# A change to a kernel

A Trainium2 kernel in Tile for eight cores. Each change is traced through the code before it is run; then its result is given, and at the end why.

## The inputs

From the reference program:

~~~python
kernel_name = 'mk_macaron_d1_jaxref_r8_8198d4'
~~~

The reference program's inputs, by name, type and shape, before any split over the cores:

~~~text
L0_attn_x: bfloat16 [2, 1024, 256]
L0_attn_Wq: bfloat16 [256, 256]
L0_attn_bq: bfloat16 [256]
L0_attn_Wk: bfloat16 [256, 64]
L0_attn_bk: bfloat16 [64]
L0_attn_Wv: bfloat16 [256, 64]
L0_attn_bv: bfloat16 [64]
L0_attn_Wo: bfloat16 [256, 256]
L0_attn_bo: bfloat16 [256]
L0_ffn_w_gate: bfloat16 [256, 1024]
L0_ffn_w_up: bfloat16 [256, 1024]
L0_ffn_w_down: bfloat16 [1024, 256]
~~~

## The kernel

This version passes the check below. Parts that the changes do not touch are left out, as marked.

~~~python
from contextlib import ExitStack
import numpy as np
import ml_dtypes
import concourse.bass as bass
from concourse import mybir
BF = mybir.dt.bfloat16
F32 = mybir.dt.float32
U16 = mybir.dt.uint16
ALU = mybir.AluOpType
AF = mybir.ActivationFunctionType
SCALE = float(1.0 / np.sqrt(8.0))
BIG = 1.0e30
def input_shard_spec():
    return {}
def _tables():
    bf = ml_dtypes.bfloat16
    row = np.arange(128)
    d = row % 8
    inv = 1.0 / 10000.0 ** (np.arange(0, 8, 2, dtype=np.float64) / 8)
    pos = 8 * np.arange(128)[None, :] + np.arange(8)[:, None]
    ang = (pos[:, None, :] * inv[d // 2][None, :, None]).astype(np.float32)
    sign = np.where(d % 2 == 0, -1.0, 1.0)[None, :, None]
# ... lines 23 to 44 left out
    def __init__(self, pool):
        self.pool, self.tile = pool, None
class Plan:
    def __init__(self, given=False):
        self.given = given
        self.ops, self.last_w, self.readers = [], {}, {}
    def op(self, eng, dur, fn, r=(), w=(), prio=0, acq=(), rel=(), lat=None, mode=None):
        i = len(self.ops)
        pred = set()
        for k in r:
            if k in self.last_w or not self.given:
                pred.add(self.last_w[k])
            self.readers.setdefault(k, []).append(i)
        for k in w:
            if k in self.last_w:
                pred.add(self.last_w[k])
            pred.update(self.readers.pop(k, ()))
            self.last_w[k] = i
        pred.discard(i)
        if lat is None:
            lat = {"LD": 0, "PE": 210, "DVE": 130, "ACT": 200, "POOL": 150}[eng]
        self.ops.append((eng, dur, fn, pred, prio, acq, rel, lat, mode, ",".join(w)))
        return i
    def run(self, pools, t0, fill=None):
        ops, n = self.ops, len(self.ops)
        succ = [[] for _ in ops]
# ... lines 71 to 82 left out
        while ready:
# ... lines 84 to 99 left out
            for e, c in per.items():
                first = min(x[0] for x in c)
                pick = min((x for x in c if x[0] <= first + 20), key=lambda x: (x[1], x[2]))
                end = pick[0] + ops[pick[2]][1] - 40
                urgent = [x for x in c if x[1] + 0.4 <= pick[1] and x[0] < end]
                if urgent and not (e == "ACT" and ops[pick[2]][1] > 600):
                    pick = min(urgent, key=lambda x: (x[1], x[0], x[2]))
                if best is None or pick[0] < best[0]:
                    best = pick
            start, _, i = best
            eng, dur, fn, _, _, acq, rel, lat, mode, lab = ops[i]
            if eng == "PE" and fill is not None:
                fill(start - free["PE"], banks, start)
            if eng == "PE":
                if mode[0] != last_mode:
                    dur = dur + 109
                last_mode = mode[0]
            end = start + dur
            free[eng] = end
# ... lines 119 to 129 left out
            for j in succ[i]:
                npred[j] -= 1
                rt[j] = max(rt[j], end + (0 if eng == ops[j][0] == "PE" else lat))
                if npred[j] == 0:
                    ready[j] = rt[j]
        assert done == n
        return end_all
def kernel(tc, ins, outs):
# ... lines 138 to 144 left out
    with ExitStack() as es:
# ... lines 146 to 149 left out
        def sb(name, shape, dt=BF):
            if name not in made:
                made[name] = cst.tile(shape, dt, name=name)
            return made[name]
        pools = {
            "S": [psum.tile([128, 2, 512], F32, name=f"s{i}") for i in range(2)],
            "O": [psum.tile([128, 512], F32, name=f"o{i}") for i in range(2)],
            "M": [psum.tile([128, 512], F32, name=f"m{i}") for i in range(2)],
            "P": [sb(f"pr{i}", [128, 2, 512]) for i in range(8)],
# ... lines 159 to 163 left out
        const = sb("const", [128, 1204])
        ident, b_mask, sel = const[:, 0:128], const[:, 128:144], const[:, 144:180]
        g_mask = const[:, 180:1204].rearrange("p (g n) -> p g n", g=8)
        wq, wkv = sb("wq", [128, 3, 256]), sb("wkv", [128, 3, 128])
# ... lines 168 to 173 left out
        def half_load(eng, t, n, h):
            eng.dma_start(out=t[:, :, 512 * h : 512 * h + 512], in_=wsrc[n][:, :, 512 * h : 512 * h + 512])
        def x_load(g):
            for b in range(2):
                nc.sync.dma_start(out=x_bf[g][64 * b : 64 * b + 64], in_=xv[g, bass.ds(sp_pid, 1), b, :, :])
        ones = sb("ones", [128, 128])
        nc.vector.memset(ones[:], 1.0)
        ident2, nident = sb("ident2", [128, 128]), sb("nident", [128, 128])
        zeros = sb("zeros", [128, 32])
# ... lines 183 to 185 left out
        v32 = [sb(f"v32_{n}", [128, 4, 8, 32]) for n in range(4)]
        for n, t in enumerate(v32):
            (nc.vector if n < 2 else nc.gpsimd).memset(t[:], 1.0)
        half_load(nc.scalar, wg, "gate", 0)
        half_load(nc.scalar, wu, "up", 0)
        nc.scalar.activation(out=tiny[:, 1:2], in_=tiny[:, 0:1], func=AF.Silu)
        x_load(0)
        nc.sync.dma_start(out=const[:, 0:180], in_=const_d[:, 0:180])
        half_load(nc.sync, wg, "gate", 1)
        half_load(nc.sync, wu, "up", 1)
        x_load(1)
        nc.sync.dma_start(out=wd[:], in_=ins["L0_ffn_w_down"].rearrange("(h p j) c -> p h j c", h=2, j=4))
        nc.sync.dma_start(out=wkv[:, 0:2, 0:64], in_=ins["L0_attn_Wk"].rearrange("(k p) f -> p k f", p=128))
        nc.sync.dma_start(out=wkv[:, 0:2, 64:128], in_=ins["L0_attn_Wv"].rearrange("(k p) f -> p k f", p=128))
        nc.sync.dma_start(out=wq[:, 0:2, :], in_=ins["L0_attn_Wq"].rearrange("(k p) f -> p k f", p=128))
        row = lambda v: v.rearrange("(o f) -> o f", o=1)
        nc.gpsimd.memset(wkv[:, 2, :], 0.0)
        nc.gpsimd.memset(wq[:, 2, :], 0.0)
        nc.sync.dma_start(out=wkv[0:1, 2, 0:64], in_=row(ins["L0_attn_bk"]))
        nc.sync.dma_start(out=wkv[0:1, 2, 64:128], in_=row(ins["L0_attn_bv"]))
        nc.sync.dma_start(out=wq[0:1, 2, :], in_=row(ins["L0_attn_bq"]))
        nc.sync.dma_start(out=rope[:], in_=rope_d[bass.ds(sp_pid, 1), :, :].rearrange("o p (h s i) -> (o p) h s i", h=2, s=2))
        nc.sync.dma_start(out=a_mask[:], in_=a_d[bass.ds(sp_pid, 1), :, :].rearrange("o p f -> (o p) f"))
        nc.sync.dma_start(out=const[:, 180:1204], in_=const_d[:, 180:1204])
        nc.sync.dma_start(out=wo[:], in_=ins["L0_attn_Wo"].rearrange("(h p) c -> p h c", p=128))
        wgv = wg[:].rearrange("p k (h q j) -> p k h j q", h=2, j=4)
        wuv = wu[:].rearrange("p k (h q j) -> p k h j q", h=2, j=4)
        mhalf = sb("mhalf", [128, 1], F32)
        nc.gpsimd.memset(mhalf[:], -0.5)
        nc.gpsimd.dma_start(out=bo[:], in_=row(ins["L0_attn_bo"]).to_broadcast([128, 256]))
        wqp = sb("wqp", [128, 2, 3, 2, 128])
        wkk = sb("wkk", [128, 2, 3, 2, 64])
        kn = (128, 128)
        k_recv = [sb(f"k_recv{n}", [128, kn[n] // 16, 8, 16]) for n in range(2)]
        k_cols = lambda pc, c, rows: k_recv[pc // 2][rows, 4 * (pc % 2) + c].rearrange("p r i -> p (r i)")
        v_recv = [sb(f"v_recv{n}", [128, 4 * kn[n]]) for n in range(2)]
        o_recv = [sb(f"o_recv{n}", [128, 8, 256]) for n in range(2)]
        ok_recv, again = sb("ok_recv", [16, 8, 1], F32), sb("again", [128, 2, 8, 256])
        okt = sb("okt", [64, 4, 2, 32])
        x1b = [sb(f"x1b_{g}", [128, 256], F32) for g in range(2)]
        x2 = [sb(f"x2_{g}", [128, 256], F32) for g in range(2)]
        y = [sb(f"y_{g}", [128, 256]) for g in range(2)]
        q_pad = [sb(f"q_pad{n}", [128, 8, 2, 64]) for n in range(4)]
        cc = es.enter_context(
            tc.collective(
                replica_groups=[list(range(8))],
                shared_outs=[t[:] for t in (*k_recv, *v_recv, *o_recv, ok_recv, again)],
                sems=15,
            )
        )
        sems = list(cc.sems)
        P = Plan()
        def arrive(key, at):
            P.op("SP_" + key, 0, lambda: None, w=[key], lat=at)
        dve = lambda n, f=1.0: 67 + 1.042 * n * f
        act = lambda n: 51 + 0.833 * n
        def mm_cost(n_mm, cols):
            return n_mm * max(33, cols * 0.513)
        def setup_weights(prio):
            cp = lambda o, i: (lambda: nc.gpsimd.tensor_copy(out=o, in_=i))
            for u in range(2):
                P.op("POOL", 283, cp(wkk[:, 0, :, u, :], wkv[:, :, 0:64]), r=["wkv"], w=[f"wk0{u}"], prio=prio)
                for e in range(2):
                    P.op(
                        "POOL", 203,
                        cp(
                            wkk[:, 1, :, u, :].rearrange("p k (m e) -> p k m e", e=2)[:, :, :, 1 - e],
                            wkv[:, :, 0:64].rearrange("p k (m e) -> p k m e", e=2)[:, :, :, e],
                        ),
                        r=["wkv"], w=[f"wk1{u}{e}"], prio=prio,
                    )
            cp = lambda o, i: (lambda: nc.scalar.copy(out=o, in_=i))
# ... lines 258 to 270 left out
        def copy_on(eng, o, i):
            if eng == "ACT":
                nc.scalar.copy(out=o, in_=i)
            else:
                nc.vector.tensor_copy(out=o, in_=i)
        def layernorm(tag, x, xkey, lo, hi, prio, ceng, scale=1.0, xeng="DVE"):
            n = hi - lo
            st, mv = sb(f"st{tag}", [128, 6], F32), sb(f"mv{tag}", [128, 2], F32)
            rs, xl = sb(f"rs{tag}", [128, 1], F32), sb(f"xl{tag}", [128, 256])
            xt = sb(f"xt{tag}", [128, 2, n])
            m = Slot("M")
            P.op("DVE", dve(256), lambda: nc.vector.bn_stats(out=st[lo:hi], in_=x()), r=xkey, w=[f"st{tag}"], prio=prio)
            P.op("DVE", 75, lambda: nc.vector.bn_aggr(out=mv[lo:hi], in_=st[lo:hi]), r=[f"st{tag}"], w=[f"mv{tag}"], prio=prio)
            P.op(
                "POOL", 175,
                lambda: nc.gpsimd.tensor_scalar(
                    out=rs[lo:hi], in0=mv[lo:hi, 1:2], scalar1=scale * scale, scalar2=1e-5, op0=ALU.mult, op1=ALU.add
                ),
                r=[f"mv{tag}"], w=[f"ve{tag}"], prio=prio - 1, lat=95,
# ... lines 290 to 296 left out
            if xeng == "DVE":
                P.op(
                    "DVE", 360,
                    lambda: nc.vector.tensor_scalar(out=xl[lo:hi], in0=x(), scalar1=mv[lo:hi, 0:1], scalar2=None, op0=ALU.subtract),
                    r=[f"mv{tag}", *xkey], w=[f"xl{tag}"], prio=prio,
                )
            else:
                P.op(
                    "ACT", act(256),
                    lambda: nc.scalar.activation(out=xl[lo:hi], in_=x(), func=AF.Identity, bias=mv[lo:hi, 0:1], scale=-1.0),
                    r=[f"mv{tag}", *xkey], w=[f"xl{tag}"], prio=prio,
                )
            eye = ident if xeng == "DVE" else nident
            P.op(
                "DVE", dve(n, 0.5) + 10,
                lambda: nc.vector.tensor_scalar(
                    out=dg[lo:hi], in0=eye[lo:hi, lo:hi], scalar1=rs[lo:hi], scalar2=scale, op0=ALU.mult, op1=ALU.mult
                ),
                r=[f"rs{tag}", "const", *(["nident"] if xeng == "ACT" else [])], w=[f"dg{tag}"], prio=prio - 1,
            )
            def tr():
                for k in range(2):
                    nc.tensor.matmul(
                        m.tile[:, n * k : n * k + n], lhsT=xl[lo:hi, 128 * k : 128 * k + 128], rhs=dg[lo:hi],
                        start=(k == 0), stop=(k == 1), skip_group_check=True,
                    )
            P.op("PE", mm_cost(2, n), tr, r=[f"xl{tag}", f"dg{tag}"], w=[f"tp{tag}"], prio=prio, acq=[m], mode=f"t{n}")
            P.op(
                ceng, (act if ceng == "ACT" else dve)(2 * n),
                lambda: copy_on(ceng, xt[:].rearrange("p k n -> p (k n)"), m.tile[:, 0 : 2 * n]),
                r=[f"tp{tag}"], w=[f"xt{tag}"], prio=prio, rel=[m],
            )
            return xt
        def ffn(tag, x, xkey, yt, lo, hi, prio, silu=False, ceng="DVE", hs_eng=("POOL", "POOL"), act_after=(), where="M", gu_after=(), pool_min=(), prio_gu=None, prio_ln=None, twice=False, kept=None, cuts=1, xeng="DVE", prio_d=None):
            if twice:
                x_t, x = x, lambda: x_t[lo:hi, :]
# ... lines 333 to 336 left out
            slots = {}
            for half in range(2):
                hk = f"{tag}_{half}"
                h = sb(f"h{hk}", [128, 4, n])
                for un in range(npc):
                    uk = f"{hk}_{un}"
                    pool = "S" if where == "HH" else where[half % len(where)]
                    key = un if where == "HH" else (half, un)
                    m = slots.setdefault(key, Slot(pool))
                    n_b = half if where == "HH" else 0
                    bank = (lambda m=m: m.tile[:]) if pool != "S" else (lambda m=m, n_b=n_b: m.tile[:, n_b, :])
                    first, last = where != "HH" or half == 0, where != "HH" or half == 1
                    js = slice(2 * un, 2 * un + 2) if npc == 2 else slice(0, 4)
                    nj = js.stop - js.start
                    th = sb(f"th{uk}", [128, 256], F32)
                    def gu(bank=bank, js=js, nj=nj, half=half):
                        v = bank().rearrange("p (w j n) -> p w j n", w=2, j=nj)
                        for w, wv in enumerate((wgv, wuv)):
                            for j in range(js.start, js.stop):
                                for k in range(2):
                                    nc.tensor.matmul(
                                        v[:, w, j - js.start, :], lhsT=wv[:, k, half, j, :], rhs=xt[:, k, :],
                                        start=(w == 0 and j == js.start and k == 0), stop=(w == 1 and j == js.stop - 1 and k == 1),
                                        skip_group_check=True,
                                    )
                    P.op("PE", mm_cost(4 * nj, n), gu, r=[f"xt{tag}", f"wgu{half}", *gu_after], w=[f"gu{uk}"], prio=prio_gu or prio, acq=[m] if first else [], mode="f")
                    def a_fn(bank=bank, th=th):
                        if silu:
                            nc.scalar.activation(out=th[:], in_=bank()[:, 0:256], func=AF.Silu)
                        else:
                            nc.scalar.activation(out=th[:], in_=bank()[:, 0:256], func=AF.Tanh, scale=0.5)
                    P.op("ACT", act(256), a_fn, r=[f"gu{uk}", *act_after], w=[f"th{uk}"], prio=prio)
                    if not silu:
                        def s_fn(bank=bank, th=th):
                            nc.vector.scalar_tensor_tensor(
                                out=th[:], in0=th[:], scalar=1.0, in1=bank()[:, 0:256], op0=ALU.add, op1=ALU.mult
                            )
                        P.op("DVE", dve(256), s_fn, r=[f"gu{uk}"], w=[f"th{uk}"], prio=prio)
                    def h_fn(bank=bank, th=th, h=h, js=js):
                        nc.vector.tensor_tensor(
                            out=h[:, js, :].rearrange("p j n -> p (j n)"), in0=th[:], in1=bank()[:, 256:512], op=ALU.mult
                        )
# ... lines 379 to 384 left out
                def abs_fn(a=a, h=h):
                    nc.vector.tensor_scalar(
                        out=a[:].rearrange("p x e n -> p (x e n)").bitcast(U16), in0=h[:].rearrange("p j n -> p (j n)").bitcast(U16),
                        scalar1=0x7FFF, scalar2=None, op0=ALU.bitwise_and,
                    )
# ... lines 390 to 408 left out
                e = hs_eng[half]
                def hs_fn(h=h, mk=mk, half=half, e=e):
                    eng = nc.gpsimd if e == "POOL" else nc.vector
                    eng.tensor_tensor(out=hs[:, half], in0=mk[:], in1=h[:], op=ALU.mult)
                P.op(e, dve(4 * n, 0.5) if e == "DVE" else 60 + 2.1 * 4 * n, hs_fn, r=[f"mk{hk}", *hks], w=[f"hs{hk}"], prio=prio)
            for col, width in [(256 // cuts * k, 256 // cuts) for k in range(cuts)]:
                m = Slot("M")
                cols = slice(col, col + width)
                def down(half, m=m, cols=cols, width=width):
                    if twice and half == 0:
                        nc.tensor.matmul(m.tile[:, 0:256], lhsT=ident2[:], rhs=x_t[:], start=True, stop=False, skip_group_check=True)
                    for j in range(4):
                        nc.tensor.matmul(
                            m.tile[lo:hi, 0:width], lhsT=hs[:, half, j, :], rhs=wd[:, half, j, cols],
                            start=(half == 0 and j == 0 and not twice), stop=(half == 1 and j == 3), skip_group_check=True,
                        )
# ... lines 425 to 448 left out
        def project(n_p, y2, ykey, g, lo, hi, prio, ceng, teng, xeng, split):
# ... lines 450 to 474 left out
            for part, (c0, m) in enumerate(parts):
# ... lines 476 to 478 left out
                def kproj(mk_=mk_, m=m, toks=toks):
                    for s in range(2):
                        for k in (2, 0, 1):
                            nc.tensor.matmul(
                                mk_.tile[:, m * s : m * s + m], lhsT=wkk[:, s, k].rearrange("p u f -> p (u f)"),
                                rhs=xt[:, k, toks] if k < 2 else ones[:, 0:m], start=(s == 0 and k == 2), stop=(s == 1 and k == 1),
                                skip_group_check=True,
                            )
# ... lines 487 to 500 left out
                    "DVE", dve(m, 0.5), lambda rk=rk, kr=kr: nc.vector.tensor_tensor(out=kr[:], in0=rk[:, 0], in1=rk[:, 1], op=ALU.add),
# ... lines 502 to 505 left out
                def sendk(kr=kr, part=part, here=here, sem=sem):
                    info[part] = cc.remote_dma_broadcast_einops(
                        here, kr[:].rearrange("p (c i) -> p c i", i=16), remote_sem=sem, repeat="R p c i -> S p c R i"
                    )
# ... lines 510 to 515 left out
                def qproj(mq=mq, m=m, toks=toks):
                    for s in range(2):
                        for t in range(2):
                            for k in (2, 0, 1):
                                nc.tensor.matmul(
                                    mq.tile[:, m * (2 * s + t) : m * (2 * s + t) + m], lhsT=wqp[:, s, k, t, :],
                                    rhs=xt[:, k, toks] if k < 2 else ones[:, 0:m], start=(s == 0 and t == 0 and k == 2),
                                    stop=(s == 1 and t == 1 and k == 1), skip_group_check=True,
                                )
# ... lines 525 to 528 left out
                P.op(
                    "DVE", dve(4 * m),
                    lambda mq=mq, rq=rq, m=m: nc.vector.tensor_tensor(
                        out=rq[:].rearrange("p s t (b i) -> p s (t b) i", i=64),
                        in0=mq.tile[:, 0 : 4 * m].rearrange("p (s b i) -> p s b i", s=2, i=64),
                        in1=tab.rearrange("p s (b i) -> p s b i", b=1).to_broadcast([128, 2, m // 32, 64]), op=ALU.mult,
                    ),
                    r=[f"qp{key}", "rope"], w=[f"rq{key}"], prio=prio + 0.01 + more, rel=[mq],
                )
                P.op(
                    "DVE", dve(2 * m, 0.5), lambda rq=rq, qr=qr: nc.vector.tensor_tensor(out=qr[:], in0=rq[:, 0], in1=rq[:, 1], op=ALU.add),
                    r=[f"rq{key}"], w=[f"qr{key}"], prio=prio + 0.01 + more,
                )
                for pc in pieces[c0 // 64 : (c0 + m) // 64]:
                    b = pc % 2 - c0 // 64
                    qs = qr[:, :, 64 * b : 64 * b + 64]
                    P.op("LD", 0, lambda: None, r=[f"kv{key}"], w=[f"kt{pc}"], prio=0, lat=0)
                    def pad(eng, pc, qs, half):
                        gs = slice(4 * half, 4 * half + 4) if half is not None else slice(0, 8)
                        ng = gs.stop - gs.start
                        eng.tensor_tensor(
                            out=q_pad[pc][:, gs], in0=qs.rearrange("p (o t) n -> p o t n", o=1).to_broadcast([128, ng, 2, 64]),
                            in1=g_mask.rearrange("p g (t n) -> p g t n", t=2)[:, gs], op=ALU.mult,
                        )
                    if pc % 2 == 0:
                        for half in range(2):
                            P.op(
                                "DVE", dve(512, 0.5), lambda pc=pc, qs=qs, half=half, pad=pad: pad(nc.vector, pc, qs, half),
                                r=[f"qr{key}", "gmask"], w=[f"q{pc}{half}"], prio=prio + 0.01 + more,
                            )
                    else:
                        def late(after, engs, pc=pc, qs=qs, key=key, pad=pad):
                            for half, e in enumerate(engs):
                                P.op(
                                    e, 1080 if e == "POOL" else dve(512, 0.5),
                                    lambda half=half, e=e: pad(nc.gpsimd if e == "POOL" else nc.vector, pc, qs, half),
                                    r=[f"qr{key}", "gmask", *after], w=[f"q{pc}{half}"], prio=prio + (3 if e == "POOL" else 0.5),
                                )
                        late_q.append(late)
            mv_ = Slot("M")
            v_src = sb(f"v_src{tag}", [16, 4 * n])
            def vproj():
                v = mv_.tile[0:16, 0 : 4 * n].rearrange("p (c f) -> p c f", f=64)
                for c in range(n // 16):
                    for k in (2, 0, 1):
                        nc.tensor.matmul(
                            v[:, c, :], lhsT=xt[:, k, 16 * c : 16 * c + 16] if k < 2 else ones[:, 0:16], rhs=wkv[:, k, 64:128],
                            start=(c == 0 and k == 2), stop=(c == n // 16 - 1 and k == 1), skip_group_check=True,
                        )
            P.op("PE", mm_cost(3 * n // 16, 64), vproj, r=[f"xt{tag}", "wkv"], w=[f"vp{tag}"], prio=prio + 0.02, acq=[mv_], mode="v")
            P.op(
                ceng, (act if ceng == "ACT" else dve)(4 * n), lambda: copy_on(ceng, v_src[:], mv_.tile[0:16, 0 : 4 * n]),
                r=[f"vp{tag}", *([f"q{pieces[0]}1"] if ceng == "DVE" else [])], w=[f"vs{tag}"], prio=prio + 0.02, rel=[mv_],
            )
            def sendv():
                info["v"] = cc.remote_dma_broadcast_einops(
                    v_recv[n_p][:], v_src[:], remote_sem=sems[2 * n_p + 1], repeat="R p f -> S (R p) f"
                )
# ... lines 587 to 601 left out
        def attention(pc, prio, prio_n, tail=False, after=(), prio_s=0.9, osb_act=False, top=None, wait=(), prio_pv=None):
# ... lines 603 to 611 left out
            for n_u, (cs, gh) in enumerate(units):
# ... lines 613 to 620 left out
                def scores(s=s, gh=gh, segs=segs):
                    for c, q0, nq, off in segs:
                        kp = 2 * (c // 4) + b
                        diag = 16 * c >= lo
                        for step in range(2 if diag else 1):
                            for u in range(2):
                                rows = slice(64 * u, 64 * u + 64)
                                sv = s.tile[:, u, off : off + 8 * nq].rearrange("p (g q) -> p g q", g=8)
                                if step == 0:
                                    nc.tensor.matmul(
                                        sv.rearrange("p (g t) q -> p g t q", g=4), lhsT=k_cols(kp, c % 4, rows),
                                        rhs=q_pad[pc][rows, 4 * gh : 4 * gh + 4, :, q0:], start=(off == 0), stop=not diag, skip_group_check=True,
                                        tile_position=(rows.start, 0),
                                    )
                                    if top is not None:
                                        nc.tensor.matmul(
                                            sv.rearrange("p (g t) q -> p g t q", g=4), lhsT=top[1][rows, gh, :],
                                            rhs=top[0][rows, :, :, q0:], start=False, stop=not diag, skip_group_check=True,
                                            tile_position=(rows.start, 0),
                                        )
                                else:
                                    nc.tensor.matmul(
                                        sv[:, :, 0:16], lhsT=a_mask[rows, :],
                                        rhs=b_mask[rows, :].rearrange("p (o q) -> p o q", o=1).to_broadcast([64, 8, 16]),
                                        start=False, stop=True, skip_group_check=True, tile_position=(rows.start, 0),
                                    )
                cost = sum(8 * nq * 0.513 + (66 if 16 * c >= lo else 0) for c, q0, nq, off in segs)
                P.op(
                    "PE", cost, scores, r=[f"q{pc}{gh}", "amask", "const", *(f"kt{k}" for k in pieces), *wait], w=[f"s{uk}"], prio=prio_s,
                    acq=[s], mode="s",
                )
                P.op(
                    "ACT", act(2 * w),
                    lambda s=s, p=p, w=w: nc.scalar.activation(out=p.tile[:, :, 0:w], in_=s.tile[:, :, 0:w], func=AF.Exp, scale=SCALE),
                    r=[f"s{uk}", *after], w=[f"p{uk}"], prio=prio, acq=[p], rel=[s],
                )
                def pv(p=p, gh=gh, segs=segs, n_u=n_u, last=(n_u >= len(units) - 2)):
                    for c, q0, nq, off in segs:
                        kp = 2 * (c // 4) + b
                        for k in range(4):
                            mv = p.tile[:, :, off : off + 8 * nq].rearrange("p u (g t q) -> p u g t q", g=4, t=2)[:, :, k]
                            ov = o.tile[32 * k : 32 * k + 32, 256 * gh : 256 * gh + 256].rearrange("p (t u q) -> p u t q", t=2, u=2)
                            nc.tensor.matmul(
                                ov[:, :, :, q0:], lhsT=v32[kp][:, c % 4, 4 * gh + k, :], rhs=mv,
                                start=(n_u == 0), stop=last and c == segs[-1][0], skip_group_check=True, tile_position=(0, 32 * k),
                            )
                    if top is None:
                        nc.tensor.matmul(
                            o.tile[0:32, 256 * gh : 256 * gh + 80], lhsT=zeros[:], rhs=ones[:, 0:80], start=False, stop=False,
                            skip_group_check=True, tile_position=(0, 0),
                        )
                P.op(
                    "PE", 43 + sum(4 * nq * 0.513 for _, _, nq, _ in segs), pv,
                    r=[f"p{uk}", *(f"vt{k}" for k in pieces)], w=[f"o{pc}"], prio=prio_pv or prio, acq=[o] if n_u == 0 else [], rel=[p], mode="p",
                )
            o_sb, at = sb(f"o_sb{pc}", [128, 512]), sb(f"at{pc}", [64, 256])
            rl, att = sb(f"rl{pc}", [64, 32], F32), sb(f"att{pc}", [128, 2, 64])
            P.op("DVE", dve(256), lambda: nc.vector.tensor_copy(out=o_sb[:, 0:256], in_=o.tile[:, 0:256]), r=[f"o{pc}"], w=[f"osb0{pc}"], prio=prio_n)
            e2 = "ACT" if tail or osb_act else "DVE"
            P.op(
                e2, (act if e2 == "ACT" else dve)(256), lambda: copy_on(e2, o_sb[:, 256:512], o.tile[:, 256:512]),
                r=[f"o{pc}"], w=[f"osb1{pc}"], prio=prio_n,
            )
            P.op("LD", 0, lambda: None, r=[f"osb0{pc}", f"osb1{pc}"], w=[f"osb{pc}"], prio=0)
            tp = t2 = yp = o
            def back(h):
                tv = tp.tile[0:64, 144 * h : 144 * h + 144].rearrange("p (k u e) -> p u k e", k=4, u=4)
                for u in range(4):
                    nc.tensor.matmul(
                        tv[:, u], lhsT=o_sb[:, 256 * h + 64 * u : 256 * h + 64 * u + 64], rhs=sel, start=(h == 0 and u == 0),
                        stop=(h == 1 and u == 3), skip_group_check=True,
                    )
            for h in range(2):
                P.op(
                    "PE", mm_cost(4, 36), lambda h=h: back(h), r=[f"osb{h}{pc}", "const", *([f"ot0{pc}"] if h else [f"osb{pc}"])],
                    w=[f"ot{h}{pc}"], prio=prio_n, mode="t128",
                )
            lv = lambda: tp.tile[0:64, 0:288].rearrange("p (h e) -> p h e", e=9)
            P.op(
                "DVE", 67 + 6.3 * 32, lambda: nc.vector.reciprocal(out=rl[:], in_=lv()[:, :, 8]), r=[f"ot0{pc}", f"ot1{pc}"], w=[f"rl{pc}"],
                prio=prio_n,
            )
            if top is None:
                for h, (bound, op) in enumerate(((1e-34, ALU.is_ge), (1e34, ALU.is_le))):
                    P.op(
                        "POOL", 160,
                        lambda h=h, bound=bound, op=op: nc.gpsimd.tensor_scalar(
                            out=okt[:, pc, h, :], in0=rl[:], scalar1=bound, scalar2=None, op0=op
                        ),
                        r=[f"rl{pc}"], w=[f"ok{pc}{h}"], prio=prio_n + 0.5,
                    )
            P.op(
                "DVE", dve(256),
                lambda: nc.vector.tensor_tensor(
                    out=at[:].rearrange("p (h d) -> p h d", d=8), in0=lv()[:, :, 0:8],
                    in1=rl[:].rearrange("p (h o) -> p h o", o=1).to_broadcast([64, 32, 8]), op=ALU.mult,
                ),
                r=[f"rl{pc}"], w=[f"at{pc}"], prio=prio_n,
            )
            def forth():
                for h in range(2):
                    nc.tensor.transpose(
                        out=t2.tile[:].bitcast(BF)[:, 64 * h : 64 * h + 64], in_=at[:, 128 * h : 128 * h + 128], identity=ident[0:64, 0:64]
                    )
            P.op("PE", mm_cost(2, 64), forth, r=[f"at{pc}"], w=[f"t2{pc}"], prio=prio_n, mode="t64")
            ce = "ACT" if tail else "DVE"
            P.op(
                ce, (act if tail else dve)(128), lambda: copy_on(ce, att[:].rearrange("p h n -> p (h n)"), t2.tile[:].bitcast(BF)[:, 0:128]),
                r=[f"t2{pc}"], w=[f"att{pc}"], prio=prio_n,
            )
            rows = slice(64 * b, 64 * b + 64)
            ycol = slice(0, 256)
            if tail:
                yp = Slot("M")
                total_slot.append(yp)
                parts = [sb(f"x1b{k}", [128, 256]) for k in range(2)]
                def cut():
                    nc.gpsimd.tensor_copy(out=parts[0][rows], in_=x1b[g][rows, :])
                P.op("POOL", 400, cut, r=[f"x1b_{pc}"], w=["x1h"], prio=9)
                P.op(
                    "POOL", 620,
                    lambda: nc.gpsimd.tensor_tensor(out=parts[1][rows], in0=x1b[g][rows, :], in1=parts[0][rows], op=ALU.subtract),
                    r=[f"x1b_{pc}", "x1h"], w=["x1l"], prio=9,
                )
                def resid():
                    for k in range(2):
                        nc.tensor.matmul(
                            yp.tile[rows, ycol], lhsT=ident[rows, rows], rhs=parts[k][rows], start=(k == 0), stop=False,
                            skip_group_check=True,
                        )
                P.op("PE", mm_cost(2, 256), resid, r=["x1h", "x1l", f"ot1{pc}"], w=["resid"], prio=prio_n, acq=[yp], mode="d64")
            def oproj():
                for h in range(2):
                    nc.tensor.matmul(
                        yp.tile[rows, ycol], lhsT=att[:, h, :], rhs=wo[:, h, :], start=(h == 0 and not tail), stop=(h == 1),
                        skip_group_check=tail,
                    )
            P.op(
                "PE", mm_cost(2, 256), oproj, r=[f"att{pc}", "wo", *(["resid"] if tail else [])],
                w=[f"x2_{pc}" if tail else f"yo{pc}"], prio=prio_n, mode="d64",
            )
            if not tail:
                P.op(
                    "DVE", dve(256),
                    lambda: nc.vector.tensor_tensor(out=x2[g][rows, :], in0=yp.tile[rows, 0:256], in1=x1b[g][rows, :], op=ALU.add),
                    r=[f"yo{pc}", f"x1b_{pc}"], w=[f"x2_{pc}"], prio=prio_n, rel=[o],
                )
            if tail:
                P.op(
                    "ACT", 1340, lambda: nc.scalar.activation(out=tiny[:, 1:2], in_=tiny[:, 0:1], func=AF.Silu),
                    r=[f"osb1{pc}"], w=["tiny"], prio=prio_n, lat=0,
                )
        def finish(tag, g, lo, hi, sem, prio, y=y, o_recv=o_recv, queue=nc.sync, **kw):
            keys = [f"x2_{2 * g + b}" for b in range(lo // 64, hi // 64)]
            kept = lambda: x2[g][lo:hi, :]
            ffn(tag, (lambda: total_slot[0].tile[lo:hi, 0:256]) if tag == "f2B" else kept, keys, y[g], lo, hi, prio, kept=kept, **kw)
            cuts = kw.get("cuts", 1)
            incs = []
            for n_c in range(cuts):
                cols = slice(256 // cuts * n_c, 256 // cuts * (n_c + 1))
                def send(cols=cols, sem=sem[n_c]):
                    here = o_recv[g][lo:hi, :, cols]
                    inc = cc.remote_dma_broadcast_einops(here, y[g][lo:hi, cols], remote_sem=sem, repeat="R p f -> S p R f")
                    incs.append((sem, inc, here))
                ck = f"{tag}{cols.start or ''}"
                P.op("LD", 0, send, r=[f"y{ck}"], w=[f"sy{ck}"], prio=prio)
            def store():
                for sem, inc, here in incs:
                    cc.wait_inc(sem, inc, acquire=[here])
                for b in range(lo // 64, hi // 64):
                    queue.dma_start(
                        out=out[b].rearrange("(i r) c -> i r c", r=8)[64 * g : 64 * g + 64], in_=o_recv[g][64 * b : 64 * b + 64]
                    )
            stores.append(lambda after=(): P.op(
                "LD", 0, store, r=[*(f"sy{tag}{k or ''}" for k in range(0, 256, 256 // cuts)), *after], w=[f"out{tag}"], prio=prio
            ))
            if tag != "f2A":
                stores.pop()()
        def agree(sem):
            cnt, okf = Slot("M"), sb("okf", [16, 1], F32)
            def count():
                for n in range(8):
                    nc.tensor.matmul(
                        cnt.tile[0:16, 0:32], lhsT=ones[0:64, 0:16], rhs=okt[:, n // 2, n % 2, :], start=(n == 0), stop=(n == 7)
                    )
            P.op(
                "PE", mm_cost(8, 32), count, r=[f"ok{pc}{h}" for pc in range(4) for h in range(2)], w=["cnt"], prio=6.9, acq=[cnt], mode="c"
            )
            P.op(
                "DVE", 110, lambda: nc.vector.tensor_reduce(out=okf[:], in_=cnt.tile[0:16, 0:32], op=ALU.add, axis=mybir.AxisListType.X),
                r=["cnt"], w=["okf"], prio=6.9, rel=[cnt],
            )
            def send():
                inc = cc.remote_dma_broadcast_einops(ok_recv[:], okf[:], remote_sem=sem, repeat="R p f -> S p R f")
                cc.wait_inc(sem, inc, acquire=[ok_recv[:]])
            P.op("LD", 0, send, r=["okf"], w=["oks"], prio=6.9, lat=1500)
            def verdict():
                nc.vector.tensor_reduce(
                    out=total[:], in_=ok_recv[:].rearrange("p r o -> p (r o)"), op=ALU.add, axis=mybir.AxisListType.X
                )
                nc.vector.tensor_scalar(out=bad[:], in0=total[:], scalar1=131072.0, scalar2=None, op0=ALU.not_equal)
            P.op("DVE", 200, verdict, r=["oks", "hsf2B_1"], w=["bad"], prio=30)
        def true_max(pc, m_row):
            g, b = divmod(pc, 2)
            mc, mm = sb("mc", [64, 4, 8, 8], F32), sb("mm", [64, 32])
            m_t = sb("m_t", [32, 64])
            for c in range(4 * g + 4):
                kp = 2 * (c // 4) + b
                for v in range(4):
                    rows = slice(64 * (v // 2), 64 * (v // 2) + 64)
                    s = pools["S"][v % 2]
                    for n in range(8):
                        o = s[0:64, n // 4, 128 * (n % 4) : 128 * (n % 4) + 128]
                        diag = c >= 4 * g
                        nc.tensor.matmul(
                            o, lhsT=q_pad[pc][rows, 4 * (v % 2) + n // 2, n % 2, :], rhs=k_cols(kp, c % 4, rows),
                            start=(n % 4 == 0), stop=(n % 4 == 3 and not diag), skip_group_check=True, tile_position=(rows.start, 0),
                        )
                        if diag:
                            nc.tensor.matmul(
                                o, lhsT=late[rows, c % 4, :], rhs=a_mask[rows, :], start=False, stop=(n % 4 == 3),
                                skip_group_check=True, tile_position=(rows.start, 0),
                            )
                    nc.vector.tensor_reduce(
                        out=mc[:, v, :, c], in_=s[0:64].rearrange("p a (n k) -> p (a n) k", k=128), op=ALU.max, axis=mybir.AxisListType.X
                    )
            nc.vector.tensor_reduce(
                out=mm[:], in_=mc[:, :, :, 0 : 4 * g + 4].rearrange("p v n c -> p (v n) c"), op=ALU.max, axis=mybir.AxisListType.X
            )
            tp = pools["M"][0][:].bitcast(BF)[0:32, 0:64]
            nc.tensor.transpose(out=tp, in_=mm[:], identity=ident[0:64, 0:64])
            nc.vector.tensor_copy(out=m_t[:], in_=tp)
            nc.gpsimd.dma_start(out=m_dram[pc], in_=m_t[:])
            for v in range(4):
# ... lines 855 to 857 left out
                )
        for key, at in (
            ("x0", 4200), ("wgu0", 4000), ("const", 4600), ("wgu1", 6300), ("x1in", 6600), ("wd", 8300), ("wkv", 8500),
            ("wq", 9000), ("rope", 10000), ("amask", 10500), ("gmask", 11000), ("bo", 11500), ("wo", 12000),
        ):
            P.op("LD", 0, lambda: None, w=[key], prio=-10, lat=at)
        setup_weights(2.2)
        P.op(
            "ACT", act(128), lambda: nc.scalar.mul(out=ident2[:], in_=ident, mul=2.0), r=["const"], w=["ident2"], prio=1.5,
        )
        P.op(
            "ACT", act(128), lambda: nc.scalar.mul(out=nident[:], in_=ident, mul=-1.0), r=["const"], w=["nident"], prio=0.5,
        )
        y2 = ffn("f1L", x_bf[0], ["x0"], None, 0, 128, 1, silu=True, ceng="ACT", hs_eng=("POOL", "DVE"), where="MS", pool_min=(0,), twice=True)
        project(0, y2, "ypf1L", 0, 0, 128, 1, "ACT", "ACT", "DVE", True)
        y2 = ffn("f1H", x_bf[1], ["x1in"], None, 0, 128, 2, silu=True, ceng="ACT", hs_eng=("POOL", "DVE"), where="OS", pool_min=(0,), twice=True)
        project(1, y2, "ypf1H", 1, 0, 128, 2, "DVE", "DVE", "DVE", False)
        late_q[0](["hsf1H_0"], ("DVE", "DVE"))
        late_q[1]([], ("POOL", "POOL"))
        P.op(
            "ACT", 1340, lambda: nc.scalar.activation(out=tiny[:, 1:2], in_=tiny[:, 0:1], func=AF.Exp),
            r=[f"thf1H_{a}_{b}" for a in range(2) for b in range(2)] + ["xtp0"], w=["tiny0"], prio=0, lat=0,
        )
        attention(0, 3.5, 2.75, after=["tiny0"], prio_s=1.9, prio_pv=2.62)
        attention(1, 4, 2.75, prio_s=1.95, prio_pv=2.63)
        attention(2, 5, 2.75, prio_s=2.6, prio_pv=2.64)
        finish("f2L", 0, 0, 128, [sems[8]], 4.5, prio_gu=2.72)
        attention(3, 6, 5.7, tail=True, prio_s=2.7, prio_pv=2.8)
        finish("f2A", 1, 0, 64, [sems[9]], 8, queue=nc.scalar, silu=True, act_after=["tiny"], where="S", gu_after=["p3_13"], prio_ln=2.8)
        finish("f2B", 1, 64, 128, [sems[10], sems[6]], 7, cuts=2, where="S", silu=True, ceng="ACT", hs_eng=("DVE", "DVE"), act_after=["tiny"], pool_min=(0, 1))
        P.op("ACT", 60, lambda: nc.scalar.copy(out=tiny[64:65, 1:2], in_=y[1][64:65, 0:1]), r=["yf2B"], w=["tiny2"], prio=7)
        stores.pop()(["tiny2"])
        total, bad = sb("total", [16, 1], F32), sb("bad", [16, 1], mybir.dt.int32)
        agree(sems[11])
        def fill(gap, banks, now):
            idle = [(t, b) for p in ("M", "S", "O") for t, b in banks[p] if t + 200 < now - gap]
            if idle and gap > 400:
                b = min(idle, key=lambda x: x[0])[1]
                o = b[:, 0, 0:128] if len(b.shape) == 3 else b[:, 0:128]
                for _ in range(int((gap - (1700 if gap == now else 300)) / (70 if now < 20000 else 78))):
                    nc.tensor.matmul(o, lhsT=ones[:], rhs=ones[:], start=True, stop=True)
        P.run(pools, 0, fill)
        redo = nc.values_load(
            bad[0:1, 0:1], min_val=0, max_val=1, skip_runtime_bounds_check_because="a comparison yields 0 or 1"
        )
        m_dram = nc.dram_tensor("m_dram", [4, 32, 64], BF)
        with tc.If(redo != 0):
# ... lines 905 to 913 left out
            P = Plan(given=True)
            for pc in range(4):
                m_row = sb(f"m_row{pc}", [128, 4, 2, 64])
                nc.vector.memset(m_row[:], 0.0)
                true_max(pc, m_row)
                attention(pc, pc, pc, top=(m_row, minus), wait=[f"x2_{pc - 1}"])
            for g in range(2):
                y2 = [sb(f"y2_{g}", [128, 256]) for g in range(2)]
# ... lines 922 to 924 left out
~~~

## The check

Each version is built for the chip and then run in the instruction-level simulator with its race detector on. The run must end, and the outputs must be finite and agree with the reference within bounds. A version can fail by a data race, a semaphore race, a deadlock, NaN or inf, wrong values, a read of memory that it has not written, or a refusal by the build. The simulator fills memory that was never written with NaN and refuses most reads of bytes that still belong to an earlier tile. Tile gives a tile its slot at its first write; tiles of one tag take their slots in the order in which the code first writes them, while other ready work may be reordered; a deadlock over slots is found when the kernel is built.

## Change 1, to the kernel above

~~~diff
--- before.py
+++ after.py
@@ -221,7 +221,7 @@
         v_recv = [sb(f"v_recv{n}", [128, 4 * kn[n]]) for n in range(2)]
         o_recv = [sb(f"o_recv{n}", [128, 8, 256]) for n in range(2)]
         ok_recv, again = sb("ok_recv", [16, 8, 1], F32), sb("again", [128, 2, 8, 256])
-        okt = sb("okt", [64, 4, 2, 32])
+        okt = sb("okt", [128, 4, 2, 16])
         x1b = [sb(f"x1b_{g}", [128, 256], F32) for g in range(2)]
         x2 = [sb(f"x2_{g}", [128, 256], F32) for g in range(2)]
         y = [sb(f"y_{g}", [128, 256]) for g in range(2)]
@@ -673,8 +673,8 @@
                     "PE", 43 + sum(4 * nq * 0.513 for _, _, nq, _ in segs), pv,
                     r=[f"p{uk}", *(f"vt{k}" for k in pieces)], w=[f"o{pc}"], prio=prio_pv or prio, acq=[o] if n_u == 0 else [], rel=[p], mode="p",
                 )
-            o_sb, at = sb(f"o_sb{pc}", [128, 512]), sb(f"at{pc}", [64, 256])
-            rl, att = sb(f"rl{pc}", [64, 32], F32), sb(f"att{pc}", [128, 2, 64])
+            o_sb, at = sb(f"o_sb{pc}", [128, 512]), sb(f"at{pc}", [128, 128])
+            rl, att = sb(f"rl{pc}", [128, 16], F32), sb(f"att{pc}", [128, 2, 64])
             P.op("DVE", dve(256), lambda: nc.vector.tensor_copy(out=o_sb[:, 0:256], in_=o.tile[:, 0:256]), r=[f"o{pc}"], w=[f"osb0{pc}"], prio=prio_n)
             e2 = "ACT" if tail or osb_act else "DVE"
             P.op(
@@ -684,20 +684,20 @@
             P.op("LD", 0, lambda: None, r=[f"osb0{pc}", f"osb1{pc}"], w=[f"osb{pc}"], prio=0)
             tp = t2 = yp = o
             def back(h):
-                tv = tp.tile[0:64, 144 * h : 144 * h + 144].rearrange("p (k u e) -> p u k e", k=4, u=4)
+                tv = tp.tile[64 * h : 64 * h + 64, 0:144].rearrange("p (k u e) -> p u k e", k=4, u=4)
                 for u in range(4):
                     nc.tensor.matmul(
-                        tv[:, u], lhsT=o_sb[:, 256 * h + 64 * u : 256 * h + 64 * u + 64], rhs=sel, start=(h == 0 and u == 0),
-                        stop=(h == 1 and u == 3), skip_group_check=True,
+                        tv[:, u], lhsT=o_sb[:, 256 * h + 64 * u : 256 * h + 64 * u + 64], rhs=sel, start=(u == 0),
+                        stop=(u == 3), skip_group_check=True,
                     )
             for h in range(2):
                 P.op(
                     "PE", mm_cost(4, 36), lambda h=h: back(h), r=[f"osb{h}{pc}", "const", *([f"ot0{pc}"] if h else [f"osb{pc}"])],
                     w=[f"ot{h}{pc}"], prio=prio_n, mode="t128",
                 )
-            lv = lambda: tp.tile[0:64, 0:288].rearrange("p (h e) -> p h e", e=9)
-            P.op(
-                "DVE", 67 + 6.3 * 32, lambda: nc.vector.reciprocal(out=rl[:], in_=lv()[:, :, 8]), r=[f"ot0{pc}", f"ot1{pc}"], w=[f"rl{pc}"],
+            lv = lambda: tp.tile[:, 0:144].rearrange("p (h e) -> p h e", e=9)
+            P.op(
+                "DVE", 67 + 6.3 * 16, lambda: nc.vector.reciprocal(out=rl[:], in_=lv()[:, :, 8]), r=[f"ot0{pc}", f"ot1{pc}"], w=[f"rl{pc}"],
                 prio=prio_n,
             )
             if top is None:
@@ -710,18 +710,17 @@
                         r=[f"rl{pc}"], w=[f"ok{pc}{h}"], prio=prio_n + 0.5,
                     )
             P.op(
-                "DVE", dve(256),
+                "DVE", dve(128),
                 lambda: nc.vector.tensor_tensor(
                     out=at[:].rearrange("p (h d) -> p h d", d=8), in0=lv()[:, :, 0:8],
-                    in1=rl[:].rearrange("p (h o) -> p h o", o=1).to_broadcast([64, 32, 8]), op=ALU.mult,
+                    in1=rl[:].rearrange("p (h o) -> p h o", o=1).to_broadcast([128, 16, 8]), op=ALU.mult,
                 ),
                 r=[f"rl{pc}"], w=[f"at{pc}"], prio=prio_n,
             )
             def forth():
                 for h in range(2):
-                    nc.tensor.transpose(
-                        out=t2.tile[:].bitcast(BF)[:, 64 * h : 64 * h + 64], in_=at[:, 128 * h : 128 * h + 128], identity=ident[0:64, 0:64]
-                    )
+                    half = slice(64 * h, 64 * h + 64)
+                    nc.tensor.transpose(out=t2.tile[:].bitcast(BF)[:, half], in_=at[half, :], identity=ident[half, half])
             P.op("PE", mm_cost(2, 64), forth, r=[f"at{pc}"], w=[f"t2{pc}"], prio=prio_n, mode="t64")
             ce = "ACT" if tail else "DVE"
             P.op(
@@ -801,13 +800,13 @@
             def count():
                 for n in range(8):
                     nc.tensor.matmul(
-                        cnt.tile[0:16, 0:32], lhsT=ones[0:64, 0:16], rhs=okt[:, n // 2, n % 2, :], start=(n == 0), stop=(n == 7)
+                        cnt.tile[0:16, 0:16], lhsT=ones[:, 0:16], rhs=okt[:, n // 2, n % 2, :], start=(n == 0), stop=(n == 7)
                     )
             P.op(
                 "PE", mm_cost(8, 32), count, r=[f"ok{pc}{h}" for pc in range(4) for h in range(2)], w=["cnt"], prio=6.9, acq=[cnt], mode="c"
             )
             P.op(
-                "DVE", 110, lambda: nc.vector.tensor_reduce(out=okf[:], in_=cnt.tile[0:16, 0:32], op=ALU.add, axis=mybir.AxisListType.X),
+                "DVE", 90, lambda: nc.vector.tensor_reduce(out=okf[:], in_=cnt.tile[0:16, 0:16], op=ALU.add, axis=mybir.AxisListType.X),
                 r=["cnt"], w=["okf"], prio=6.9, rel=[cnt],
             )
             def send():
~~~

### Trace

1. Hunks in order.
- `okt`: `[64, 4, 2, 32]` becomes `[128, 4, 2, 16]`, bf16 SBUF.
- `at`: `[64, 256]` becomes `[128, 128]`. `rl`: `[64, 32]` becomes `[128, 16]`.
- `back(h)`: output moves from `tp.tile[0:64, 144h:144h+144]` to `tp.tile[64h:64h+64, 0:144]`. `start` is now `u == 0` and `stop` is `u == 3`, for each h. The bank is O's.
- `lv`: all 128 partitions, columns 0:144, 16 heads by 9. The reciprocal's cost changes.
- The normalising multiply: broadcast `[128, 16, 8]`.
- `forth`: the inputs are `at[half, :]` with `ident[half, half]`; the output is the same two column blocks of `t2`, still O's bank.
- `count`: K goes from 64 to 128 and N from 32 to 16. The `tensor_reduce` covers 16 columns.
- No semaphore or pool tag changes. SBUF use does not grow: per partition `at` and `rl` halve, and so does `okt`.

2. Does `back` still produce the right values? For h=0, u=0 to 3, `lhsT=o_sb[:, 64u:64u+64]` has K=128 and M=64, and the output is partitions 0:64. `tv[:, u]` addresses columns 36k + 9u + e with k in 0..3 and e in 0..8, so the four u fill 144 columns once. For h=1, `lhsT` is columns 256+64u and the output is partitions 64:128, same columns. Head index 4k+u of half h therefore sits at partition 64h+q. Previously it sat at partition q, column block h. The mapping is consistent.

3. Can the second `start=True` destroy the first half's sums? h=0 writes quadrants 0 and 1, and h=1 writes quadrants 2 and 3. The Trainium skill's PSUM page says that the first-matmul flag clears bits over the bank in the quadrants written only, and that groups in different quadrants are independent. Within one h, u=1 to 3 run without `start` on columns whose bits were just cleared, so they overwrite. Nothing is lost.

4. Are the two halves of `back` a bank conflict? Both contract over all 128 rows, K=128. They differ only in column tile, 0 against 64, on disjoint partitions, which the PSUM page allows in one bank at the same time. The earlier reads of the bank, `o_sb[:, 0:256]` and `o_sb[:, 256:512]`, precede both: h=0 lists `osb{pc}` and h=1 lists `ot0{pc}`. Tile then orders the bank accesses between engines. No fault here.

5. DVE steps. `reciprocal(out=rl[:], in_=lv()[:, :, 8])` is `[128, 16]` from `[128, 16]`. The multiply takes `lv()[:, :, 0:8]`, `[128, 16, 8]`, as its one PSUM tensor, and a broadcast `rl`, which is SBUF. The output `at` viewed as `(h d)` is 16 by 8 = 128 columns. Every partition of columns 0:144 was written by `back`. Shapes and sources agree.

6. The verdict count. `okt[:, pc, h, :]` is `[128, 16]` and `rl` is `[128, 16]`. `count` sums eight blocks of 128 by 16: 8 * 2048 = 16384 for each output row after the reduce. Before it was 8 * 64 * 32 = 16384. Over eight ranks this is 131072, the constant in `verdict`. `ones` is `[128, 128]` and set to 1.0 in full, so `ones[:, 0:16]` is written. The count closes.

7. Does `forth` give the same data? For h=0 the input is `at[0:64, 0:128]`, transposed to `[128, 64]` at bf16 columns 0:64. For h=1 it is `at[64:128, 0:128]` with `ident[64:128, 64:128]`, which is a 64 by 64 identity if `ident` is one, to columns 64:128. Input and identity start on the same partition. Row d + 8 * head, column q of block h matches the old `att`. Each output run is even and aligned to 4 bytes. The values are right if the two writes land undisturbed.

8. What orders the two transposes against each other? Before, both had `at[:, ...]` on partitions 0:64 and `ident[0:64, 0:64]`, so both used rows 0 to 63 of the array. Now:
- h=0: K=64 on partitions 0:64, row tile 0, output on 128 partitions of `t2.tile`.
- h=1: K=64 on partitions 64:128, row tile 64, output on the same 128 partitions.

`t2 = o`, and O's tiles are `[128, 512]` F32, 2048 bytes a partition, one bank. The outputs are bytes 0:128 and 128:256 of that same bank, in all four quadrants. The columns are disjoint, but the bank × quadrant is shared.

9. Is queue order enough between them? The tensor engine page says small-K matmuls on distinct row groups run concurrently, with starts about 4 ns apart. The PSUM page says that different row tiles cannot access one PSUM bank at the same time, that software must synchronise them, and that two such TensorE writes in one bank × quadrant raise the collision error. Nothing printed sits between the two calls: they are consecutive trips of `for h in range(2)` inside one `P.op`, with no reader of the bank between. Tile gives two TensorE instructions queue order only, and that is not sufficient across these two row tiles.

10. Do other places show this pairing to be kept apart? In `scores`, `rows = slice(64 * u, ...)` writes `s.tile[:, u, ...]`, and S tiles are `[128, 2, 512]`, so each row tile has its own bank. In `true_max`, v=0 and v=2 reuse one S tile with different rows, but the `tensor_reduce` of that tile comes between. `resid` uses one `rows` only, and `oproj` after it has K=128, which spans those rows too. `forth` is now the one printed place where row tiles 0 and 64 write one bank back to back.

11. Could a dependency separate them anyway? Both read `at`, written by a single multiply over all 128 partitions, so both become ready together. `r=[f"at{pc}"]` is the only listed key. The pattern repeats for pc=0 to 3, and again in the block under `tc.If`. Neither transpose waits for the other.

12. Weighing. The layout, clear bits, shapes, and count of 131072 all hold, so wrong values by indexing are not expected. What remains is the pair of transposes in `forth`, from row tiles 0 and 64 into one O bank, present on every schedule from the first `attention` onward. The forecast is a PSUM bank conflict reported as a race. The doubt left is whether the check models overlap of row tiles for transposes.

Verdict before the run: it fails with a data race (chance of passing: 17 in 100).

### Result

The version failed with a data race.

~~~text
concourse.bass_interp.WorkerRaceCondition: Worker process crashed during simulation: 1 (exit code 1), 2 (exit code 1), 3 (exit code 1), 4 (exit code 1), 5 (exit code 1), 6 (exit code 1), 7 (exit code 1), 8 (exit code 1)
Worker 1 raised bass_rust.PsumBankConflict: PSUM bank conflict (core 0): PE WRITE(o0_104) and the earlier PE WRITE(o0_104) both use PSUM bank 4, partitions 0-31, and nothing orders them: the earlier instruction is PE instruction #916 and engine PE is only synchronized with PE instructions through #898. PSUM collision: two Tensor Engine matmuls from different row tiles (stationary operands at SBUF partitions 0 and 64, tiling mode 64x128) write the same PSUM bank quadrant (partitions 0-127 and 0-127) without ordering. The PE array runs different row tiles of one tiling mode concurrently; on trn2 [cut]
Prior Instruction I-968 :  PE Matmult out=[dt.bfloat16@o0_104_set:[[1024, 128], [1, 64]]] in=[dt.bfloat16@const_123_set:[[1204, 64], [1, 64]], dt.bfloat16@at0_269_set:[[128, 64], [1, 128]]] start_tensor_calc=True stop_tensor_calc=True is_transpose=True tile_size=(64, 128) tile_position=(0, 0) ldweights=False  layer=timed_kernel
Current Instruction I-969 :  PE Matmult out=[dt.bfloat16@o0_104_set+64:[[1024, 128], [1, 64]]] in=[dt.bfloat16@const_123_set+77120:[[1204, 64], [1, 64]], dt.bfloat16@at0_269_set+8192:[[128, 64], [1, 128]]] start_tensor_calc=True stop_tensor_calc=True is_transpose=True tile_size=(64, 128) tile_position=(64, 0) ldweights=False  update:S[PE_88]+=2 layer=timed_kernel
Prior Instruction Traceback:
File "kernel.py", line 898, in kernel
P.run(pools, 0, fill)
File "kernel.py", line 123, in run
fn()
File "kernel.py", line 723, in forth
nc.tensor.transpose(out=t2.tile[:].bitcast(BF)[:, half], in_=at[half, :], identity=ident[half, half])
E
~~~

## Trying a fix

Steps 8 and 9 found this: I-968 and I-969 are the two transposes of `forth`, at tile positions (0, 0) and (64, 0), both in `o0_104`, bank 4. The earlier is PE #916, synchronisation reaches #898. One transpose over 128 rows gives the same columns.

~~~diff
--- before.py
+++ after.py
@@ -719,7 +719,5 @@
             )
             def forth():
-                for h in range(2):
-                    half = slice(64 * h, 64 * h + 64)
-                    nc.tensor.transpose(out=t2.tile[:].bitcast(BF)[:, half], in_=at[half, :], identity=ident[half, half])
+                nc.tensor.transpose(out=t2.tile[:].bitcast(BF)[:, 0:128], in_=at[:, :], identity=ident[:, :])
             P.op("PE", mm_cost(2, 64), forth, r=[f"at{pc}"], w=[f"t2{pc}"], prio=prio_n, mode="t64")
             ce = "ACT" if tail else "DVE"
~~~

With K=128 a single transpose occupies all rows, so no second row tile meets it in the bank. Row p = 64h + q of `at` becomes column 64h + q, which is where `att` expects block h. The neighbours `back` and `oproj` also contract over 128 rows, and tile sizes, keys and semaphores stay. The remaining risk is a fault hidden by the first, such as in the changed `okt` count or in a left-out line. Chance of passing: 90 in 100.

The patched version was refused by the build.

~~~text
(TensorTensor: I-485)Source Kernel "test_kernel:timed_kernel"File "kernel.py",line 395 [ERROR] [NCC_EBIR039] Integer operation min with dtype uint16 not supported on Pool engine - This operation/dtype combination is not supported on Pool engine. Bitwise ops (and, or, xor, not) are only supported on DVE for 32-bit integers. abs_value_int is a unary op and not valid for TensorTensor.
~~~

### A second try, on top of the first

The collision is no longer reported, so the first cause fits; a refusal now shows instead. It names I-485, a TensorTensor at line 395: an integer min on uint16, not supported on the Pool engine. Line 395 is among the left-out lines 390 to 408 of `ffn`, right after `abs_fn`, whose views are `bitcast(U16)`. Neither change 1 nor the first patch touches it, and no printed line shows why the kernel before the change got past it. Likely `pool_min` picks the halves whose min goes to Pool: (0,) for f1L and f1H, (0, 1) for f2B, and () by default, as for f2L and f2A. A repair must keep every such min off Pool. Setting `pool_min` to () inside `ffn` also covers calls in left-out lines, which edits at the three printed calls might miss.

~~~diff
--- before.py
+++ after.py
@@ -336,4 +336,5 @@
             hs = sb(f"hs{tag}", [128, 2, 4, n])
             slots = {}
+            pool_min = ()
             for half in range(2):
                 hk = f"{tag}_{half}"
~~~

With `pool_min` empty each half should take the path that f2L and f2A already take, so no uint16 min should reach Pool, and the values stay the same. The planner will order operations differently, which could expose a slot or ordering fault. The larger doubt is that line 395 is not printed: its engine may be chosen otherwise, and since that line also stood in the passing kernel, the refusal may have a further source. Chance of passing: 50 in 100.

The patched version passed the check.

The last run confirms both edits together: the pair in `forth` is cured, and the uint16 min is refused no longer. The first edit alone was refused by the build, the second was never tried without the first, and the patched version was not run on a chip. That `pool_min` steers line 395 was guessed from left-out lines; it gives up Pool's share of that work. "The collision is no longer reported" proved nothing yet: no simulator result is printed for the refused version.

## Why change 1 failed

The deciding rule is on the Trainium skill's PSUM page: different row tiles must not write one bank at the same time, and software must order them. Before the change both transposes read partitions 0:64, so they shared row tile 0. A chip would probably be harmed: the page measured error 1004 or silently wrong sums for such matmul writes, and a transpose is a matmul in transpose mode. This pair on a chip is not run.

A refusal by the build followed, apart from the race. Its rule is in the build's message: an integer min on uint16 is not supported on the Pool engine. Emptying `pool_min` removed it, which bears out that the argument sends this min to Pool. The `pool_min` arguments stand unchanged in the kernel that passed, so change 1 did not write that operation, and no printed line tells why it was refused only then.

The trace in hindsight. Steps 8 and 9 decided it and hold: two row tiles, one O bank, all four quadrants, and queue order only between two TensorE instructions. Step 11 added that nothing else separates them.

Recounted: 8 × 128 × 16 = 16384, and times 8 ranks 131072; `back` fills 4 × 4 × 9 = 144 columns in each half; the outputs of `forth` occupy bytes 0:128 and 128:256.

The doubt in step 12, whether the check models row-tile overlap for transposes, is settled: both named instructions carry `is_transpose=True`. The patched version kept the new shapes of `okt`, `at` and `rl`, the new `back` and the new `count`, and passed, which agrees with the layout that steps 2 to 6 give. That pass does not isolate the count in step 6.

The trace did not look at the min on Pool, which lies in left-out lines of `ffn` that the change does not touch. Two further points rested on left-out lines: that `ident` is an identity, which step 7 left as a condition, and that `o` is a slot of the O pool, which the tensor name in the message confirms for pc 0.

To carry over. When a change puts two matmuls or transposes of one tiling mode on different row tiles, as here K=64 at partitions 0 and 64, check whether both write the same PSUM bank and quadrants with nothing ordering them; disjoint columns and PE queue order do not protect different row tiles of one tiling mode.
